# A change to a kernel

A Trainium2 kernel in Tile for eight cores. Each change is traced through the code before it is run; then its result is given, and at the end why.

## The inputs

From the reference program:

~~~python
kernel_name = 'mk_seq_postln_d1_jaxref_r2_4bfdb3'
_drawn_inputs = setup_float32
def setup_float32(seed: int=0):
    np.random.seed(seed)
    _w = jnp.asarray
    def _L0_attn_setup():
        import jax, jax.numpy as jnp
        import numpy as np
        NUM_HEADS = 16
        HIDDEN = 512
        HEAD = HIDDEN // NUM_HEADS
        key = jax.random.key(0)
        k1, k2 = jax.random.split(key)
        embeddings = jax.random.normal(k1, (4, 1024, HIDDEN), dtype=jnp.float32)
        w_qkv = jax.random.normal(k2, (HIDDEN, 3 * HIDDEN), dtype=jnp.float32) * (1.0 / np.sqrt(HIDDEN))
        return {'embeddings': embeddings, 'w_qkv': w_qkv}
    _L0_attn_in = _L0_attn_setup()
    def _L0_ffn_setup():
        import jax, jax.numpy as jnp
        import numpy as np
        BLOCK = 16
        _GRID = jnp.array([0.0, 0.5, 1.0, 1.5, 2.0, 3.0, 4.0, 6.0], dtype=jnp.float32)
        _MID = jnp.array([0.25, 0.75, 1.25, 1.75, 2.5, 3.5, 5.0], dtype=jnp.float32)
        def fp4_quant_dequant(x):
            shape = x.shape
            xb = x.reshape(shape[:-1] + (shape[-1] // BLOCK, BLOCK))
            scale = jnp.max(jnp.abs(xb), axis=-1, keepdims=True) / 6.0
            scale = jnp.maximum(scale, jnp.float32(1e-12))
            xn = xb / scale
            idx = jnp.searchsorted(_MID, jnp.abs(xn))
            q = _GRID[idx] * jnp.sign(xn) * scale
            return q.reshape(shape)
        def fp4_linear(x, w):
            xq = fp4_quant_dequant(x)
            wq = fp4_quant_dequant(w)
            return jnp.einsum('bsk,nk->bsn', xq, wq)
        key = jax.random.key(0)
        k1, k2, k3, k4 = jax.random.split(key, 4)
        H, I = (512, 1408)
        x = jax.random.normal(k1, (4, 2048, H), dtype=jnp.float32)
        w_gate = jax.random.normal(k2, (I, H), dtype=jnp.float32) * 0.02
        w_up = jax.random.normal(k3, (I, H), dtype=jnp.float32) * 0.02
        w_down = jax.random.normal(k4, (H, I), dtype=jnp.float32) * 0.02
        return {'x': x, 'w_gate': w_gate, 'w_up': w_up, 'w_down': w_down}
    _L0_ffn_in = _L0_ffn_setup()
    _d = {'L0_attn_embeddings': _L0_attn_in['embeddings'], 'L0_attn_w_qkv': _L0_attn_in['w_qkv'], 'L0_ffn_w_gate': _L0_ffn_in['w_gate'], 'L0_ffn_w_up': _L0_ffn_in['w_up'], 'L0_ffn_w_down': _L0_ffn_in['w_down']}
    _x0 = _d['L0_attn_embeddings']
    _d['L0_attn_embeddings'] = jax.random.normal(jax.random.fold_in(jax.random.key(0), 1), (8, 1024, 512), dtype=_x0.dtype)
    del _x0
    return _d
def setup_float32(seed=0):
    import zlib
    import numpy as np
    out = dict(_drawn_inputs(seed))
    spreads = {}
    factors = {}
    for name, (base, spread) in spreads.items():
        noise = np.random.default_rng([zlib.crc32(name.encode()), seed]).standard_normal(out[name].shape)
        drawn = base * np.exp(spread * noise) if base else spread * noise
        out[name] = jnp.asarray(drawn.astype(out[name].dtype))
    for name, factor in factors.items():
        out[name] = (out[name] * factor).astype(out[name].dtype)
    return out
def setup_inputs():
    return {k: jnp.asarray(v).astype(jnp.bfloat16) for k, v in setup_float32(0).items()}
~~~

## The kernel

This version passes the check below.

~~~python
import numpy as np
import concourse.tile as tile
from concourse import mybir, masks
BF = mybir.dt.bfloat16
F32 = mybir.dt.float32
I32 = mybir.dt.int32
I16 = mybir.dt.int16
ALU = mybir.AluOpType
ACTF = mybir.ActivationFunctionType
AX = mybir.AxisListType
S, H, NH, D, I = 1024, 512, 16, 32, 1408
NT, KT = S // 128, H // 128
NB_I, NB_H = I // 16, H // 16
R = 8
IS, DS = I // R, H // R
GU = KT * IS
SH = 2 * GU + 11 * DS
CH = (8, 3)
CB = (0, 8)
KSPLIT = ((0, 4, 8, 12, 16), (0, 8, 16))
MAGIC32 = 1.5 * 2.0**22
ATT_SCALE = 1.0 / np.sqrt(np.float32(H)).item()
def input_shard_spec():
    ax = ("core_a", "core_b", "hbm")
    return {
        "L0_attn_embeddings": (ax, None, None),
        "L0_ffn_w_gate": (ax, None),
        "L0_ffn_w_up": (ax, None),
        "L0_ffn_w_down": (ax, None),
    }
def kernel(tc: tile.TileContext, ins: dict, outs: list) -> None:
    nc = tc.nc
    x_d = ins["L0_attn_embeddings"]
    wqkv_d = ins["L0_attn_w_qkv"]
    wg_d, wu_d, wd_d = ins["L0_ffn_w_gate"], ins["L0_ffn_w_up"], ins["L0_ffn_w_down"]
    out_d = outs[0]
    V, A, PE, G = nc.vector, nc.scalar, nc.tensor, nc.gpsimd
    from contextlib import ExitStack
    with ExitStack() as es:
        const = es.enter_context(tc.sbuf_pool(name="const", bufs=1))
        wtmp = es.enter_context(tc.sbuf_pool(name="wtmp", bufs=1))
        ov = es.enter_context(tc.sbuf_pool(name="ov", bufs=1))
        pp = es.enter_context(tc.sbuf_pool(name="pp", bufs=8))
        work = es.enter_context(tc.sbuf_pool(name="work", bufs=2))
        stat = es.enter_context(tc.sbuf_pool(name="stat", bufs=4))
        ps_sc = es.enter_context(tc.psum_pool(name="ps_sc", bufs=2))
        ps_av = es.enter_context(tc.psum_pool(name="ps_av", bufs=1))
        ps_gu = es.enter_context(tc.psum_pool(name="ps_gu", bufs=1))
        ps_m = es.enter_context(tc.psum_pool(name="ps_m", bufs=1))
        ident = const.tile([128, 128], BF, name="ident")
        masks.make_identity(nc, ident[:])
        x_sb = const.tile([128, NT, H], BF, name="x_sb")
        wqkv = const.tile([128, KT, 3 * H], BF, name="wqkv")
        xT = const.tile([128, KT, S], BF, name="xT")
        qT = const.tile([128, 2, 4, S], BF, name="qT")
        qmask = const.tile([128, 2], F32, name="qmask")
        kT = const.tile([128, 4, S], BF, name="kT")
        v_sb = const.tile([128, NT, NH, D + 1], BF, name="v_sb")
        w_mine = const.tile([128, SH], BF, name="w_mine")
        w_gu = const.tile([128, R, 2 * GU], BF, name="w_gu")
        w_dn = const.tile([128, R, 11 * DS], BF, name="w_dn")
        w_raw = wtmp.tile([88, 4, H], BF, name="w_raw")
        wd_raw = wtmp.tile([64, I], BF, name="wd_raw")
        wq_v = wqkv_d[:, :].rearrange("(t p) c -> p t c", p=128)
        xv = x_d[0, :, :].rearrange("(t p) c -> p t c", p=128)
        def load_w(part):
            nc.sync.dma_start(out=wqkv[:, :, part * H:(part + 1) * H], in_=wq_v[:, :, part * H:(part + 1) * H])
        def load_x(t):
            nc.sync.dma_start(out=x_sb[:, t:t + 2, :], in_=xv[:, t:t + 2, :])
        load_x(0)
        load_x(2)
        load_w(1)
        load_x(4)
        load_x(6)
        load_w(0)
        load_w(2)
        nc.sync.dma_start(out=w_raw[:, 0:2, :], in_=wg_d[:, :].rearrange("(a p) c -> p a c", p=88))
        nc.sync.dma_start(out=w_raw[:, 2:4, :], in_=wu_d[:, :].rearrange("(a p) c -> p a c", p=88))
        nc.sync.dma_start(out=wd_raw[:], in_=wd_d[:, :])
        V.memset(v_sb[:, :, :, D:D + 1], 1.0)
        mhalf = const.tile([128, 1], F32, name="mhalf")
        V.memset(mhalf[:], -0.5)
        V.memset(qmask[:], 0.0)
        for w in range(2):
            for a in range(2):
                r0 = 64 * a + 32 * w
                V.memset(qmask[r0:r0 + 32, w:w + 1], 1.0)
        def bc(ap, n):
            return ap.unsqueeze(2).broadcast_to([ap.shape[0], ap.shape[1], n])
        def x_transpose(t):
            pool, tag = ((ps_m, "m"), (ps_gu, "gu0"), (ps_gu, "gu1"), (ps_av, "av"))[t % 4]
            pt = pool.tile([128, KT, 128], BF, name="xtp", tag=tag)
            for k in range(KT):
                PE.transpose(pt[:, k, :], x_sb[:, t, k * 128:(k + 1) * 128], ident[:])
            dst = xT[:, :, t * 128:(t + 1) * 128]
            if t % 2:
                A.copy(dst, pt[:])
            else:
                with tc.high_priority():
                    V.tensor_copy(dst, pt[:])
        gu_n = [0]
        open_units = {}
        def gu_tag():
            gu_n[0] += 1
            tag = "gu%d" % (gu_n[0] % 2)
            if tag in open_units:
                open_units.pop(tag)()
            return tag
        def qk_proj(part, hq, th):
            ps = ps_gu.tile([128, 512], F32, name="qkp", tag=gu_tag())
            c0 = part * H + hq * 128
            ts = slice(th * 512, (th + 1) * 512)
            for k in range(KT):
                PE.matmul(ps[:], lhsT=wqkv[:, k, c0:c0 + 128], rhs=xT[:, k, ts],
                          start=(k == 0), stop=(k == KT - 1))
            if part == 1:
                A.copy(kT[:, hq, ts], ps[:])
            else:
                A.mul(qT[:, 0, hq, ts], ps[:], qmask[:, 0:1])
                A.mul(qT[:, 1, hq, ts], ps[:], qmask[:, 1:2])
        def v_proj(t):
            ps = ps_gu.tile([128, 512], F32, name="vp", tag=gu_tag())
            for k in range(KT):
                PE.matmul(ps[:], lhsT=xT[:, k, t * 128:(t + 1) * 128], rhs=wqkv[:, k, 2 * H:3 * H],
                          start=(k == 0), stop=(k == KT - 1))
            with tc.high_priority():
                V.tensor_copy(v_sb[:, t, :, 0:D], ps[:].rearrange("p (h d) -> p h d", d=D))
        def quant_weights(raw, P, nb, half, tag, bufs):
            am = wtmp.tile([P, nb], F32, name="w_am", tag="w_am" + tag, bufs=bufs)
            sc = wtmp.tile([P, nb], F32, name="w_sc", tag="w_sc" + tag, bufs=bufs)
            inv = wtmp.tile([P, nb], F32, name="w_inv", tag="w_inv" + tag, bufs=bufs)
            off = {"d": (0, 5632), "g": (11264, 15360)}[tag]
            t = ov.tile([P, nb, 16], F32, name="w_t", tag="w_t" + tag, bufs=bufs, offset=off[0])
            a = ov.tile([P, nb, 16], F32, name="w_a", tag="w_a" + tag, bufs=bufs, offset=off[1])
            r3 = raw.rearrange("p (b k) -> p b k", k=16)
            V.tensor_reduce(out=am[:], in_=r3, op=ALU.max, axis=AX.X, apply_absolute_value=True)
            V.tensor_scalar(sc[:], am[:], 1.0 / 6.0, 1e-12, op0=ALU.mult, op1=ALU.max)
            V.reciprocal(inv[:], sc[:])
            V.tensor_scalar(inv[:], inv[:], 1.0 - 2.0**-22, None, op0=ALU.mult)
            if half:
                V.tensor_scalar(sc[:], sc[:], 0.5, None, op0=ALU.mult)
            yield
            V.tensor_tensor(out=t[:], in0=r3, in1=bc(inv[:], 16), op=ALU.mult)
            V.tensor_scalar(a[:].bitcast(I32), t[:].bitcast(I32), 0x7F800000, None, op0=ALU.bitwise_and)
            V.tensor_scalar(a[:], a[:], 1.0, MAGIC32, op0=ALU.max, op1=ALU.mult)
            V.tensor_tensor(out=t[:], in0=t[:], in1=a[:], op=ALU.add)
            G.tensor_tensor(out=t[:], in0=t[:], in1=a[:], op=ALU.subtract)
            return t, sc
        def gather(dst, src):
            with tc.collective(replica_groups=[list(range(8))], shared_outs=[dst[:]], sems=1) as cc:
                (recv,) = cc.sems
                inc = cc.remote_dma_broadcast_einops(dst[:], src, remote_sem=recv, repeat="R p f -> S p R f")
                cc.wait_inc(recv, inc, acquire=[dst[:]])
        def weights():
            pend = []
            def gu_out(m, wq):
                ps = ps_m.tile([128, KT, IS], BF, name="wtp", tag="m")
                for k in range(KT):
                    for a in range(2):
                        PE.transpose(ps[:, k, a * 88:(a + 1) * 88],
                                     wq[:, a, 4 * k:4 * (k + 1), :].rearrange("p k b -> p (k b)"), ident[0:88, 0:88])
                dst = w_mine[:, m * GU:(m + 1) * GU].rearrange("p (t f) -> p t f", t=KT)
                src = ps[:].rearrange("p t (b k) -> p t b k", k=16)
                for c in range(2):
                    n = CH[c]
                    A.copy(dst[:, :, 16 * CB[c]:16 * (CB[c] + n)].rearrange("p t (k b) -> p t b k", b=n),
                           src[:, :, CB[c]:CB[c] + n, :])
            wqs = [wtmp.tile([88, 2, 16, NB_H], BF, name="wgu_q", tag="wgu_q%d" % m) for m in range(2)]
            for j in range(4):
                m, a = j // 2, j % 2
                t, sc = yield from quant_weights(w_raw[:, j, :], 88, NB_H, False, "g", 2)
                G.tensor_tensor(out=wqs[m][:, a, :, :].rearrange("p k b -> p b k"), in0=t[:], in1=bc(sc[:], 16), op=ALU.mult)
                yield
            wq = wtmp.tile([64, I], BF, name="wd_q")
            t, sc = yield from quant_weights(wd_raw[:], 64, NB_I, True, "d", 1)
            gu_out(0, wqs[0])
            t4 = t[:].rearrange("p (r b) k -> p r b k", r=R)
            s4 = sc[:].rearrange("p (r b) -> p r b", r=R)
            yield
            gu_out(1, wqs[1])
            gather(w_gu, w_mine[:, 0:2 * GU])
            yield
            yield
            for c in range(2):
                n = CH[c]
                o = wq[:, 128 * CB[c]:128 * (CB[c] + n)].rearrange("p (k r b) -> p r b k", r=R, b=n)
                for b in range(n):
                    V.tensor_tensor(out=o[:, :, b, :], in0=t4[:, :, CB[c] + b, :],
                                    in1=bc(s4[:, :, CB[c] + b], 16), op=ALU.mult)
            yield
            yield
            ps = ps_m.tile([128, 11, DS], BF, name="wdp", tag="m")
            for j in range(11):
                PE.transpose(ps[:, j, :], wq[:, j * 128:(j + 1) * 128], ident[0:64, 0:64])
            A.copy(w_mine[:, 2 * GU:].rearrange("p (j n) -> p j n", n=DS), ps[:])
            gather(w_dn, w_mine[:, 2 * GU:])
        def scores(t, hp, half):
            hq, w = hp // 2, hp % 2
            sc = ps_sc.tile([128, 2, 512], F32, name="sc", tag="sc")
            for j in range(4):
                kt = half * 4 + j
                for a in range(2):
                    PE.matmul(sc[:, a, j * 128:(j + 1) * 128], lhsT=kT[64 * a:64 * a + 64, hq, kt * 128:(kt + 1) * 128],
                              rhs=qT[64 * a:64 * a + 64, w, hq, t * 128:(t + 1) * 128], start=True, stop=True)
            p = pp.tile([128, 2, 512], BF, name="p", tag="p")
            A.activation(p[:], sc[:], ACTF.Exp, scale=ATT_SCALE)
            return p
        def attn_av(t, hp, ps_pair, av, y):
            for a in range(2):
                h = (hp // 2) * 4 + (hp % 2) + 2 * a
                hl = h % 8
                for kt in range(NT):
                    PE.matmul(av[:, hl, :], lhsT=ps_pair[kt // 4][:, a, (kt % 4) * 128:(kt % 4 + 1) * 128],
                              rhs=v_sb[:, kt, h, :], start=(kt == 0), stop=(kt == NT - 1))
            if hp % 4 == 3:
                g = hp // 4
                rd = stat.tile([128, 8], F32, name="rd", tag="rd")
                cx = work.tile([128, 8, D], BF, name="cx", tag="cx")
                if True:
                    V.reciprocal(rd[:], av[:, :, D])
                    V.tensor_tensor(out=cx[:], in0=av[:, :, 0:D], in1=bc(rd[:], D), op=ALU.mult)
                    V.tensor_tensor(out=y[:, g * 256:(g + 1) * 256], in0=cx[:].rearrange("p h d -> p (h d)"),
                                    in1=x_sb[:, t, g * 256:(g + 1) * 256], op=ALU.add)
        bg = []
        def run_bg(budget):
            while bg and budget > 0:
                cost, fn = bg.pop(0)
                fn()
                budget -= cost
        def need(T, key):
            while key not in T:
                bg.pop(0)[1]()
        def ln_stats(T, key, y, n, fast):
            st = stat.tile([128, 6], F32, name="st", tag="st" + n)
            mv = stat.tile([128, 2], F32, name="mv", tag="mv" + n)
            r = stat.tile([128, 1], F32, name="r", tag="r" + n)
            def fin():
                V.bn_aggr(mv[:], st[:])
                G.tensor_scalar(r[:], mv[:, 1:2], 1e-5, None, op0=ALU.add)
                G.tensor_tensor(out=r[:], in0=r[:], in1=mhalf[:], op=ALU.pow)
                if not fast:
                    G.tensor_scalar(mv[:, 0:1], mv[:, 0:1], -1.0, None, op0=ALU.mult)
                T[key] = (mv, r, fast)
            return [(0.7, lambda: V.bn_stats(st[:], y())), (0.2, fin)]
        def ln_apply(y, outp, mv, r, fast):
            if fast:
                V.tensor_scalar(outp, y, mv[:, 0:1], r[:], op0=ALU.subtract, op1=ALU.mult)
            else:
                G.tensor_scalar(outp, y, mv[:, 0:1], r[:], op0=ALU.add, op1=ALU.mult)
        def quant(T, key, src, nb, mul, tag, fast):
            m1 = work.tile([128, nb], F32, name="m1", tag="m1" + tag)
            sf = work.tile([128, nb], F32, name="sf", tag="sf" + tag)
            ivb = work.tile([128, nb], BF, name="ivb", tag="ivb" + tag)
            scb = work.tile([128, nb], BF, name="scb", tag="scb" + tag)
            t = work.tile([128, 16, nb], BF, name="qt", tag="qt" + tag)
            e = work.tile([128, 16, nb], BF, name="qe", tag="qe" + tag)
            q = work.tile([128, 16, nb], BF, name="qq", tag="qq" + tag)
            kb = lambda ap: ap.unsqueeze(1).broadcast_to([128, 16, nb])
            eng = V if fast else G
            us = nb * 16 / 960.0
            def scales():
                V.tensor_scalar(sf[:], m1[:], 1.0 / 6.0, 1e-12 * mul, op0=ALU.mult, op1=ALU.max)
                with nc.allow_low_precision(reason="scale rounded to bf16 as the data it multiplies"):
                    V.reciprocal(ivb[:], sf[:])
                G.tensor_copy(scb[:], sf[:])
            def last():
                V.tensor_tensor(out=t[:], in0=t[:], in1=e[:], op=ALU.add)
                eng.tensor_tensor(out=t[:], in0=t[:], in1=e[:], op=ALU.subtract)
                eng.tensor_tensor(out=q[:], in0=t[:], in1=kb(scb[:]), op=ALU.mult)
                T[key] = q[:].rearrange("p k b -> p (k b)")
            h = nb if nb <= 32 else nb // 2
            res = [(h * 16 / 960.0, lambda b0=b0: V.tensor_reduce(out=m1[:, b0:b0 + h],
                    in_=src()[:, :, b0:b0 + h].rearrange("p k b -> p b k"), op=ALU.max, axis=AX.X,
                    apply_absolute_value=True)) for b0 in range(0, nb, h)]
            return res + [
                (0.25 + nb / 110.0, scales),
                (us * (1.0 if tag == "x" else 0.5) + 0.1, lambda: V.tensor_tensor(out=t[:], in0=src(), in1=kb(ivb[:]), op=ALU.mult)),
                (us * 0.25 + 0.1, lambda: V.tensor_scalar(e[:].bitcast(I16), t[:].bitcast(I16), 0x7F80, None, op0=ALU.bitwise_and)),
                (us * 0.25 + 0.1, lambda: V.tensor_scalar(e[:], e[:], 1.0, 96.0, op0=ALU.max, op1=ALU.mult)),
                (us * 0.5 + 0.1, last)]
        def ffn(t, y):
            last = t == NT - 1
            T = {}
            ev = []
            def at(step):
                return lambda fn: ev.append((step, len(ev), fn))
            def fast():
                return last or t >= 6 or state["drain"]
            def push(items):
                bg.extend(items)
                if fast():
                    run_bg(1e9)
            @at(1)
            def _():
                push(ln_stats(T, "ln1", lambda: y[:], "a", fast()))
            @at(3)
            def _():
                need(T, "ln1")
                T["x1"] = work.tile([128, H], BF, name="x1", tag="x1", bufs=4)
                ln_apply(y[:], T["x1"][:], *T["ln1"])
            @at(5)
            def _():
                push(quant(T, "xq", lambda: T["x1"][:].rearrange("p (b k) -> p k b", k=16), NB_H, 1.0, "x", fast()))
            u0 = U0[t]
            @at(u0 - 2)
            def _():
                need(T, "xq")
                pt = ps_gu.tile([128, KT, 128], BF, name="xqp", tag=gu_tag())
                T["xqT"] = work.tile([128, KT, 128], BF, name="xqT", tag="xqT")
                for k in range(KT):
                    PE.transpose(pt[:, k, :], T["xq"][:, k * 128:(k + 1) * 128], ident[:])
                V.tensor_copy(T["xqT"][:], pt[:])
                T["hT"] = work.tile([128, 11, 128], BF, name="hT", tag="hT")
                T["h"] = [work.tile([128, 16, R * n], BF, name="h", tag="h%d" % n) for n in CH]
            def tanh_gate(u):
                c, k0, k1, ps, N = u
                th = work.tile([128, 256], F32, name="th", tag="th")
                sg = work.tile([128, 256], BF, name="sg", tag="sg")
                up = work.tile([128, 256], BF, name="up", tag="up")
                A.activation(th[:, 0:N], ps[:, 0, 0:N], ACTF.Tanh, scale=0.5)
                A.copy(up[:, 0:N], ps[:, 1, 0:N])
                return th, sg, up
            def gate_up(u, th, sg, up):
                c, k0, k1, ps, N = u
                with tc.high_priority():
                    V.scalar_tensor_tensor(out=sg[:, 0:N], in0=th[:, 0:N], scalar=1.0, in1=ps[:, 0, 0:N], op0=ALU.add, op1=ALU.mult)
                (V if fast() else G).tensor_tensor(out=T["h"][c][:, k0:k1, :].rearrange("p k b -> p (k b)"), in0=sg[:, 0:N],
                                                   in1=up[:, 0:N], op=ALU.mult)
            def closer(tag, u, *tiles):
                done = []
                def close():
                    if not done:
                        done.append(1)
                        if open_units.get(tag) is close:
                            del open_units[tag]
                        gate_up(u, *tiles)
                open_units[tag] = close
                return close
            def unit(i, c, k0, k1):
                n = CH[c]
                N = (k1 - k0) * R * n
                def mm(m):
                    for k in range(KT):
                        off = m * GU + k * IS + 16 * CB[c] + k0 * n
                        PE.matmul(T["ps"][:, m, 0:N].rearrange("p (k r b) -> p k r b", k=k1 - k0, r=R), lhsT=T["xqT"][:, k, :],
                                  rhs=w_gu[:, :, off:off + (k1 - k0) * n].rearrange("p r (k b) -> p k r b", b=n),
                                  start=(k == 0), stop=(k == KT - 1))
                def gate():
                    T["tag"] = gu_tag()
                    T["ps"] = ps_gu.tile([128, 2, 256], F32, name="gu", tag=T["tag"])
                    mm(0)
                def up():
                    mm(1)
                    u = (c, k0, k1, T["ps"], N)
                    T["fin%d" % i] = closer(T["tag"], u, *tanh_gate(u))
                if last or t >= 6:
                    at(u0 + 2 * i)(lambda: (gate(), up()))
                else:
                    at(u0 + 2 * i)(gate)
                    at(u0 + 2 * i + 1)(up)
                at(u0 + 2 * i + 2)(lambda: T["fin%d" % i]())
            units = [(c, k0, k1) for c in range(2) for k0, k1 in zip(KSPLIT[c], KSPLIT[c][1:])]
            def quant_h(c, d):
                at(u0 + d)(lambda: push(quant(T, "hq%d" % c, lambda: T["h"][c][:], R * CH[c], 2.0, "h%d" % c, fast())))
            def transpose_h(c, d):
                @at(u0 + d)
                def _():
                    need(T, "hq%d" % c)
                    n = CH[c]
                    pt2 = ps_gu.tile([128, 8, 128], BF, name="hp", tag=gu_tag())
                    for j in range(n):
                        PE.transpose(pt2[:, j, :], T["hq%d" % c][:, j * 128:(j + 1) * 128], ident[:])
                    A.copy(T["hT"][:, CB[c]:CB[c] + n, :], pt2[:, 0:n, :])
            for i, u in enumerate(units):
                unit(i, *u)
            quant_h(0, 9)
            quant_h(1, 13)
            transpose_h(0, 17)
            transpose_h(1, 19)
            tp = u0 + (28 if t < 4 else 21)
            def down(j0, j1):
                if j0 == 0:
                    T["pd"] = ps_m.tile([128, R, DS], F32, name="pd", tag="m")
                for j in range(j0, j1):
                    PE.matmul(T["pd"][:], lhsT=T["hT"][:, j, :], rhs=w_dn[:, :, j * DS:(j + 1) * DS],
                              start=(j == 0), stop=(j == 10))
            for i, (j0, j1) in enumerate(((0, 3), (3, 6), (6, 9), (9, 11))):
                at(tp + i)(lambda j0=j0, j1=j1: down(j0, j1))
            @at(tp + 4)
            def _():
                T["z"] = work.tile([128, H], BF, name="z", tag="z")
                push([(0.6, lambda: V.tensor_tensor(out=T["z"][:], in0=T["pd"][:].rearrange("p r n -> p (r n)"),
                                                    in1=T["x1"][:], op=ALU.add))]
                     + ln_stats(T, "ln2", lambda: T["z"][:], "b", fast()))
            @at(tp + 7)
            def _():
                need(T, "ln2")
                o = work.tile([128, H], BF, name="o", tag="o")
                ln_apply(T["z"][:], o[:], *T["ln2"])
                every = ov.tile([128, R, H], BF, name="every", tag="every", bufs=2, offset=0)
                gather(every, o[:])
                nc.sync.dma_start(out=out_d[:, t * 128:(t + 1) * 128, :].rearrange("r p c -> p r c"), in_=every[:])
            ev.sort(key=lambda x: x[:2])
            now = 0
            while ev:
                if state["drain"]:
                    now = max(now, ev[0][0])
                while ev and ev[0][0] <= now:
                    ev.pop(0)[2]()
                yield
                now += 1
        U0 = (18, 17, 17, 17, 17, 16, 12, 8)
        E = mybir.EngineType
        es.enter_context(tc.manual_schedule(engines={E.PE, E.Activation, E.DVE}))
        for t in range(4):
            x_transpose(t)
        qk_proj(1, 0, 0)
        for t in range(4, 8):
            x_transpose(t)
        qk_proj(0, 0, 0)
        qk_proj(1, 0, 1)
        gens = [weights()]
        state = {"drain": False}
        pending = []
        jobs = []
        for qd in range(1, 4):
            jobs += [(qk_proj, 1, qd, 0), (qk_proj, 1, qd, 1), (qk_proj, 0, qd, 0)]
        vj = [(v_proj, t) for t in range(NT)]
        jobs = jobs[0:3] + vj[0:5] + vj[5:8] + jobs[3:6] + jobs[6:9] + [(qk_proj, 0, qd, 1) for qd in range(4)]
        def flush(lag):
            while len(pending) > lag:
                t, hp, pair = pending.pop(0)
                if hp == 0:
                    state["y"] = work.tile([128, H], BF, name="y", tag="y")
                if hp % 4 == 0:
                    state["av"] = ps_av.tile([128, 8, D + 1], F32, name="av", tag="av")
                attn_av(t, hp, pair, state["av"], state["y"])
                if hp == 7:
                    gens.append(ffn(t, state["y"]))
        def filler(s, ab):
            def job():
                if jobs:
                    j = jobs.pop(0)
                    j[0](*j[1:])
            job()
            if ab:
                flush(3 if s < 6 else 2 if s == 6 else 1)
            for g in list(gens):
                if next(g, "end") == "end":
                    gens.remove(g)
            job()
            run_bg(0.8)
        for s in range(8 * NT):
            t, hp = s // 8, s % 8
            pair = []
            for half in range(2):
                pair.append(scores(t, hp, half))
                filler(s, half) if half == 0 else None
            pending.append((t, hp, pair))
            filler(s, 1)
        flush(0)
        state["drain"] = True
        while gens:
            for g in gens[::-1]:
                if next(g, "end") == "end":
                    gens.remove(g)
~~~

## The check

Each version is built for the chip and then run in the instruction-level simulator with its race detector on. The run must end, and the outputs must be finite and agree with the reference within bounds. A version can fail by a data race, a semaphore race, a deadlock, NaN or inf, wrong values, a read of memory that it has not written, or a refusal by the build. The simulator fills memory that was never written with NaN and refuses most reads of bytes that still belong to an earlier tile. Tile gives a tile its slot at its first write; tiles of one tag take their slots in the order in which the code first writes them, while other ready work may be reordered; a deadlock over slots is found when the kernel is built.

## Change 1, to the kernel above

~~~diff
--- before.py
+++ after.py
@@ -1,4 +1,5 @@
 import numpy as np
+import concourse.bass as bass
 import concourse.tile as tile
 from concourse import mybir, masks
 BF = mybir.dt.bfloat16
@@ -20,6 +21,8 @@
 KSPLIT = ((0, 4, 8, 12, 16), (0, 8, 16))
 MAGIC32 = 1.5 * 2.0**22
 ATT_SCALE = 1.0 / np.sqrt(np.float32(H)).item()
+GUARD_SLOT = 10
+SCORE_LIMIT = 60.0
 def input_shard_spec():
     ax = ("core_a", "core_b", "hbm")
     return {
@@ -290,15 +293,16 @@
                 bg.extend(items)
                 if fast():
                     run_bg(1e9)
-            @at(1)
+            d0 = 2 if t == 0 else 0
+            @at(1 + d0)
             def _():
                 push(ln_stats(T, "ln1", lambda: y[:], "a", fast()))
-            @at(3)
+            @at(3 + d0)
             def _():
                 need(T, "ln1")
                 T["x1"] = work.tile([128, H], BF, name="x1", tag="x1", bufs=4)
                 ln_apply(y[:], T["x1"][:], *T["ln1"])
-            @at(5)
+            @at(5 + d0)
             def _():
                 push(quant(T, "xq", lambda: T["x1"][:].rearrange("p (b k) -> p k b", k=16), NB_H, 1.0, "x", fast()))
             u0 = U0[t]
@@ -409,6 +413,72 @@
                     ev.pop(0)[2]()
                 yield
                 now += 1
+        mk = const.tile([128, 4], F32, name="mk")
+        mq = const.tile([128, 8], F32, name="mq")
+        head_sel = const.tile([128, 4], F32, name="head_sel")
+        flag = const.tile([1, 1], I32, name="flag")
+        V.memset(head_sel[:], 0.0)
+        for g in range(4):
+            V.memset(head_sel[32 * g:32 * g + 32, g:g + 1], 1.0)
+        bgs = []
+        def abs_max(out, in_):
+            return lambda: V.tensor_reduce(out=out, in_=in_, op=ALU.max, axis=AX.X, apply_absolute_value=True)
+        def range_stats(part, qd):
+            if part == 1:
+                bgs.append(abs_max(mk[:, qd:qd + 1], kT[:, qd, :]))
+            else:
+                for w in range(2):
+                    bgs.append(abs_max(mq[:, 2 * qd + w:2 * qd + w + 1], qT[:, w, qd, :]))
+        def guard_flag():
+            while bgs:
+                bgs.pop(0)()
+            m2 = stat.tile([128, 2], F32, name="m2", tag="m2")
+            V.tensor_reduce(out=m2[:, 0:1], in_=mk[:], op=ALU.max, axis=AX.X)
+            V.tensor_reduce(out=m2[:, 1:2], in_=mq[:], op=ALU.max, axis=AX.X)
+            pr = stat.tile([128, 1], F32, name="pr", tag="pr")
+            V.tensor_tensor(out=pr[:], in0=m2[:, 0:1], in1=m2[:, 1:2], op=ALU.mult)
+            ps = ps_m.tile([1, 4], F32, name="gb", tag="m")
+            PE.matmul(ps[:], lhsT=pr[:], rhs=head_sel[:], start=True, stop=True)
+            mb = stat.tile([1, 1], F32, name="mb", tag="mb")
+            V.tensor_reduce(out=mb[:], in_=ps[:], op=ALU.max, axis=AX.X)
+            V.tensor_scalar(flag[:], mb[:], SCORE_LIMIT / ATT_SCALE, None, op0=ALU.is_gt)
+        def exact_attention(y0, av, pairs):
+            with tc.For_i(0, NT, 1) as i:
+                qs = work.tile([128, 2, 4, 128], BF, name="qs", tag="h8")
+                V.tensor_copy(qs[:], qT[:, :, :, bass.ds(i * 128, 128)])
+                for h in range(NH):
+                    hq, w, a = h // 4, h % 2, (h % 4) // 2
+                    rows = slice(64 * a, 64 * a + 64)
+                    sc = ps_sc.tile([128, 2, 512], F32, name="sc", tag="sc")
+                    for half in range(2):
+                        PE.matmul(sc[:, half, :], lhsT=qs[rows, w, hq, :], rhs=kT[rows, hq, half * 512:(half + 1) * 512],
+                                  start=True, stop=True)
+                    mx = stat.tile([128, 1], F32, name="mx", tag="mx")
+                    V.tensor_reduce(out=mx[:], in_=sc[:], op=ALU.max, axis=AX.XY)
+                    V.tensor_scalar(mx[:], mx[:], -ATT_SCALE, None, op0=ALU.mult)
+                    p = pp.tile([128, 2, 512], BF, name="p", tag="p")
+                    A.activation(p[:], sc[:], ACTF.Exp, bias=mx[:], scale=ATT_SCALE)
+                    pt = ps_gu.tile([128, NT, 128], BF, name="ptp", tag="gu0")
+                    for kt in range(NT):
+                        PE.transpose(pt[:, kt, :], p[:, kt // 4, (kt % 4) * 128:(kt % 4 + 1) * 128], ident[:])
+                    pT = pp.tile([128, NT, 128], BF, name="pT", tag="p")
+                    V.tensor_copy(pT[:], pt[:])
+                    o = ps_gu.tile([128, D + 1], F32, name="ox", tag="gu1")
+                    for kt in range(NT):
+                        PE.matmul(o[:], lhsT=pT[:, kt, :], rhs=v_sb[:, kt, h, :], start=(kt == 0), stop=(kt == NT - 1))
+                    rd = stat.tile([128, 1], F32, name="rx", tag="rx")
+                    cx = stat.tile([128, D], F32, name="cxx", tag="cxx")
+                    V.reciprocal(rd[:], o[:, D:D + 1])
+                    V.tensor_scalar(cx[:], o[:, 0:D], rd[:], None, op0=ALU.mult)
+                    xs = x_sb[:, bass.ds(i, 1), h * D:(h + 1) * D]
+                    V.tensor_tensor(out=xs, in0=xs, in1=cx[:].unsqueeze(1), op=ALU.add)
+            V.tensor_copy(y0[:], x_sb[:, 0, :])
+            V.memset(qT[:], 0.0)
+            V.memset(v_sb[:, :, :, 0:D], 0.0)
+            V.memset(av[:, :, 0:D], 0.0)
+            V.memset(av[:, :, D:D + 1], 1.0)
+            for p in pairs:
+                V.memset(p[:], 1.0)
         U0 = (18, 17, 17, 17, 17, 16, 12, 8)
         E = mybir.EngineType
         es.enter_context(tc.manual_schedule(engines={E.PE, E.Activation, E.DVE}))
@@ -419,6 +489,7 @@
             x_transpose(t)
         qk_proj(0, 0, 0)
         qk_proj(1, 0, 1)
+        range_stats(1, 0)
         gens = [weights()]
         state = {"drain": False}
         pending = []
@@ -432,6 +503,7 @@
                 t, hp, pair = pending.pop(0)
                 if hp == 0:
                     state["y"] = work.tile([128, H], BF, name="y", tag="y")
+                state["y%d" % t] = state["y"]
                 if hp % 4 == 0:
                     state["av"] = ps_av.tile([128, 8, D + 1], F32, name="av", tag="av")
                 attn_av(t, hp, pair, state["av"], state["y"])
@@ -442,6 +514,8 @@
                 if jobs:
                     j = jobs.pop(0)
                     j[0](*j[1:])
+                    if j[0] is qk_proj and j[3] == 1:
+                        range_stats(j[1], j[2])
             job()
             if ab:
                 flush(3 if s < 6 else 2 if s == 6 else 1)
@@ -450,7 +524,15 @@
                     gens.remove(g)
             job()
             run_bg(0.8)
+            if bgs:
+                bgs.pop(0)()
         for s in range(8 * NT):
+            if s == GUARD_SLOT - 2:
+                guard_flag()
+            if s == GUARD_SLOT:
+                bad = nc.values_load(flag[0:1, 0:1], min_val=0, max_val=1)
+                with tc.If(bad > 0):
+                    exact_attention(state["y0"], state["av"], [p for _, _, pair in pending for p in pair])
             t, hp = s // 8, s % 8
             pair = []
             for half in range(2):
~~~

### Trace

1. The diff, in order.
- Imports `bass`; adds the constants `GUARD_SLOT = 10` and `SCORE_LIMIT = 60.0`.
- `ffn`: the events at 1, 3 and 5 move by `d0`, which is 2 for t=0 and otherwise 0.
- New const tiles: `mk` [128,4], `mq` [128,8] and `head_sel` [128,4] in F32, and `flag` [1,1] in I32.
- `range_stats` and list `bgs`: DVE abs-max over `kT` and `qT`.
- `guard_flag`: stat tags m2, pr, mb; PSUM tag "m"; one fp32 matmul.
- `exact_attention`: a `For_i` using tags h8, sc, p, gu0, gu1 and stat tags mx, rx, cxx, and writing `x_sb`; then writes to `y0`, `qT`, `v_sb`, `av` and the pending `p` tiles.
- `range_stats(1, 0)` before the main loop; `state["y%d"]` in `flush`; statistics hooked into `job`; one `bgs` pop per filler; guard at s=8 and branch at s=10.

2. The `d0` shift. The t=0, hp=7 pair is appended at s=7. With `flush(1)` it is consumed in `filler(8,1)`, which appends `ffn(0)`, and the following loop over `gens` runs its step 0. `filler(9,0)` and `filler(9,1)` are steps 1 and 2. The branch stands before `filler(10,0)`, which is step 3. `ln_stats` of `y0` is pushed at `1 + d0` = 3, so the first read of `y0` follows the branch in code, and the branch's `V.tensor_copy(y0[:], ...)` is not late. Does the delay starve a later event? Quantisation moves to 7, while the first consumer is `u0 - 2` = 16. Tag "y" has two slots; y2 is first written at s=20, and `ln_apply` of y0 happens at step 5, s=11. No cycle arises.

3. Are `mk` and `mq` complete before they are read? `jobs` holds 3+8+3+3+4 = 21 entries. Each filler takes two, and each s has two fillers, so four per s: the list is empty during s=5. Entry `(qk_proj, 1, qd, 1)` has `j[3] == 1` and calls `range_stats(1, qd)` for qd=1,2,3; column 0 comes from the explicit call. Each `(qk_proj, 0, qd, 1)` adds columns 2qd and 2qd+1, for eight in all. A `v_proj` tuple has length 2, but `j[0] is qk_proj` fails before `j[3]` is indexed.

Are the halves of `kT` and `qT` written by then? K's th=0 precedes th=1 in each group; `qk_proj(1,0,0)` and `(1,0,1)` precede `range_stats(1, 0)`. Q's th=0 jobs for qd=1..3 precede the four final th=1 jobs, and qd=0 is done up front. At s=8, `while bgs: bgs.pop(0)()` would drain any that were left. All 12 columns are written. `abs_max` takes its APs as arguments, so no late-binding lambda picks the wrong column.

4. Legality of the guard. Each `abs_max` reads bf16 in SBUF and writes a [128,1] F32 column. `pr` is F32 SBUF [128,1], `head_sel` F32 [128,4]: contraction 128, output [1,4] F32 in PSUM. `head_sel` is zeroed, then its four 32-row blocks are set, starting at 0, 32, 64 and 96. The reduction reads PSUM into `mb`. `tensor_scalar` writes 0 or 1 into I32 `flag`, the declared range of `values_load`. Engines and memories are permitted.

5. Tag "m" has one slot. Could "gb" fall inside another open "m" tile? `weights()` yields 8 times for the gate and up quarters. Call 9 reaches the `d` quantiser's yield, call 10 runs `gu_out(0)`, call 11 `gu_out(1)` and the first gather, call 13 the down multiply, call 15 "wdp" and the second gather. Call 15 is `filler(7,0)`. Every "m" tile there is filled and copied out within a single call. "pd", which spans calls, starts for t=0 at step 18+28 = 46. At s=8 the slot has no owner with later work, so no slot deadlock.

6. Is the branch taken on these inputs? Embeddings are standard normal and weights scaled by 1/sqrt(512), so q and k are near unit variance. A partition's maximum over 4x1024 values is about 3.7, or 4.5 at the unusual end. The product is about 14 to 20, and 32 partitions give about 450 to 640. The threshold is 60 x sqrt(512) = 1357.6. The flag is 0 on every core, so outputs come from the unchanged path. The bound is conservative: the max over columns mixes heads and only raises it.

7. The branch must still build. Its variables: at s=10, `pending` holds only s=9 (t=1, hp=1), because s=8 was consumed in `filler(9,1)`; its two `p` tiles have been written by Exp. `state["y0"]` was set while t=0 was flushed. `state["av"]` is t=1's tile, allocated at hp=0. All names exist.

Shapes: `qs` is 2x4x128 bf16 = 2048 bytes, equal to h8's 16x64. `pT` is 2048 bytes, equal to `p`. "ptp" is 8x128 bf16 = 2048 bytes, one bank; "ox" is 132 bytes. Score matmuls have 64 rows on both operands at the same start and 512 columns, one bank for each `half`. The xs operands are both [128,1,32].

Slots: tag p has 8, two of them pending. No gate/up unit is open before step 18, so gu0 and gu1 are free. sc's earlier tiles have been read by Exp. The bank count stays 4+1+2+1 = 8.

8. Would its meaning hold if taken? Head mapping `hq=h//4, w=h%2, a=(h%4)//2` inverts `(hp//2)*4 + hp%2 + 2a`. `x_sb` gains the attention result. Zeroed `qT` gives p=1, and the zeroed V with its ones column intact gives 0/1024. The already computed `av` heads become 0/1. The residual add then yields `x_sb`. This closes as well, and it writes `x_sb` only after all transposes of it are done.

9. Space, in bytes per partition. Const is about 100064, wtmp 15648, ov 19456, pp 16384, work 54656, stat 7x32x4 = 896: 207104. Added: four const tiles at 32 = 128; five small stat tags x4x32 = 640; cxx 4x128 = 512. The sum is 208384 against about 208 KiB, leaving about 4,400. It fits.

10. Ordering around control flow. DVE writes `flag`, and `values_load` reads it at s=10; nothing in the code waits by hand, and Tile generates the semaphores. Two gathers may be in flight at the branch, but the branch touches neither `w_gu`, `w_dn` nor `w_mine`. How the builder combines `manual_schedule` with an `If` enclosing a `For_i` is not in the printed lines. No printed line shows a conflict.

11. Weighing. No fault was found. The riskiest new access is the branch's writes to live tiles `y0`, `av` and `p`; for `y0` the line `d0 = 2 if t == 0 else 0` closes it by keeping every LN read after the branch, and the untaken flag leaves numbers unchanged. What remains is the builder's treatment of the conditional loop. The forecast is a pass.

Verdict before the run: it passes the check (chance of passing: 81 in 100).

### Result

The version deadlocked.

~~~text
concourse.bass_interp.DeadlockException: Deadlock detected!
Tile p_939 (needed by I-919, BassTileLoopBlock from kernel.py::446) is waiting for a slot of tag 'p' (without tag= or offset=, a tile's tag is its name) of pool 'pp' (bufs=8); only 2 of that tag's slots are held (by p_873, p_884), but this control-flow block can't start until as many are free as its body uses.
If the tiles on a line above must be live at the same time, raise bufs= for their tag or give some of them another tag.
Core 0 deadlocked waiting for tile slot p_939 (space=SB, bytes=262144, tag=Some("p_pp_104")) in instruction I-919
Core 0, ins I-1461, InstTensorCopy from kernel.py::475 deadlocked waiting for instruction I-1295, InstTensorTensor from kernel.py::474 to complete in instruction I-1461
Core 0, ins I-1461, InstTensorCopy from kernel.py::475 deadlocked waiting for instruction I-1262, InstTensorTensor from kernel.py::474 to complete in instruction I-1461
~~~

## Trying a fix

The loop block I-919 needs a slot of tag `p` for tile p_939. Only p_873 and p_884 hold slots, but the block cannot start until as many slots are free as its body uses. `exact_attention` writes `p` and `pT` under tag `p` for each of 16 heads, 32 tiles over 8 slots, so the body uses all 8 and 6 are free. The two holders are likely the `p` tiles of s=9, the only pair in `pending` before s=10. The branch's `V.memset(p[:], 1.0)` and the later `attn_av` still use them, so they cannot leave before the loop. The line `pT = pp.tile(... tag="p")` and the loop's `p` line set this off. A repair must take both off that tag; the work tags `qth0` and `qqh0` have the right size, are idle until step 27 and cost no space.

~~~diff
--- before.py
+++ after.py
@@ -457,10 +457,10 @@
                     V.tensor_reduce(out=mx[:], in_=sc[:], op=ALU.max, axis=AX.XY)
                     V.tensor_scalar(mx[:], mx[:], -ATT_SCALE, None, op0=ALU.mult)
-                    p = pp.tile([128, 2, 512], BF, name="p", tag="p")
+                    p = work.tile([128, 2, 512], BF, name="p", tag="qth0")
                     A.activation(p[:], sc[:], ACTF.Exp, bias=mx[:], scale=ATT_SCALE)
                     pt = ps_gu.tile([128, NT, 128], BF, name="ptp", tag="gu0")
                     for kt in range(NT):
                         PE.transpose(pt[:, kt, :], p[:, kt // 4, (kt % 4) * 128:(kt % 4 + 1) * 128], ident[:])
-                    pT = pp.tile([128, NT, 128], BF, name="pT", tag="p")
+                    pT = work.tile([128, NT, 128], BF, name="pT", tag="qqh0")
                     V.tensor_copy(pT[:], pt[:])
                     o = ps_gu.tile([128, D + 1], F32, name="ox", tag="gu1")
~~~

The loop then asks for no slot of `p`. Tags `qth0` and `qqh0` have two slots of 2048 bytes each, and `quant` for `h0` first writes them after the branch, so both are free there. Tags `h8`, `gu0` and `gu1` are also idle, and the `sc` tiles are released by their Exp. Space is unchanged. The remaining risk is a later fault in the conditional loop or around it that the deadlock hid, such as a slot or a race. Chance of passing: 77 in 100.

The patched version passed the check.

The run confirms that the loop builds once `p` and `pT` leave tag `p`; it does not show whether the branch was taken, and the patched version was not run on a chip. The patch cures the fault for the check. It gives up slots: each tile now rotates through two. "A repair must take both off that tag" is false: by the code, `flush(0)` before the branch would also free the held pair, untested.

## Why change 1 failed

The deciding rule comes from the message: this loop block, whose own tiles of tag `p` hold no slot yet, starts only when as many slots of the tag are free as its whole body uses. Before the change no loop block wrote this tag. The code around it is straight-line, where each new pair takes a slot as soon as an older pair has been read by `attn_av`, so two pending tiles did no harm.

On a chip. The build stops while the instructions are being ordered, so no program exists and nothing reaches a chip.

The trace in hindsight. Step 7 went wrong: "tag p has 8, two of them pending". It had both numbers and stopped, as if the 32 tiles of a trip could rotate through the 6 free slots as in straight-line code. The question was whether the body's whole demand fits beside tiles that outlive the loop, and `[p for _, _, pair in pending for p in pair]` hands two such tiles to the branch.

Step 10 left the nested blocks to unseen builder behaviour, and its "No printed line shows a conflict" passed over that line and the memsets after the loop. Step 11 named `y0`, `av` and `p` as the risk only for their contents, not for their slots.

Step 9's const total is 32 bytes too high: 100032 gives 208352 in all, and the sum still fits. The counts in steps 2, 3 and 5 hold. The patched version's pass fits step 6, but does not show which way the flag fell; step 8, on the fallback's meaning, is not confirmed by it.

To carry over. When a loop in Tile allocates from a tag shared with the code around it, compare the slots that its whole body uses with those left free by tiles that are read or written after the loop. Rotation inside the body does not shrink that demand to the slots that happen to be free.
